# A change to a kernel

A Trainium2 kernel in Tile. Each change is traced through the code before it is run; then its result is given, and at the end why.

## The inputs

From the reference program:

~~~python
kernel_name = 'mk_seq_postln_d2_jaxref_r4_4921a9'
~~~

The reference program's inputs, by name, type and shape:

~~~text
L0_attn_x: float32 [8, 512, 256]
L0_attn_conv_w: float32 [3, 256, 4]
L0_attn_conv_b: float32 [3, 256]
L0_attn_wr_w: float32 [3, 256, 256]
L0_attn_wr_b: float32 [3, 256]
L0_attn_wi_w: float32 [3, 256, 256]
L0_attn_wi_b: float32 [3, 256]
L0_attn_log_a: float32 [3, 256]
L0_attn_wo_w: float32 [3, 256, 256]
L0_attn_norm_w: float32 [3, 256]
L0_attn_norm_out_w: float32 [256]
L0_ffn_Wg: float32 [256, 8]
L0_ffn_W1: float32 [8, 256, 512]
L0_ffn_W2: float32 [8, 512, 256]
L1_attn_Wq: float32 [256, 256]
L1_attn_Wk: float32 [256, 256]
L1_attn_Wv: float32 [256, 256]
L1_attn_rel_table: float32 [511, 16]
L1_attn_gamma: float32 [256]
L1_attn_beta: float32 [256]
L1_ffn_router_w: float32 [256, 16]
L1_ffn_router_b: float32 [16]
L1_ffn_w1: float32 [16, 256, 512]
L1_ffn_b1: float32 [16, 512]
L1_ffn_w2: float32 [16, 512, 256]
L1_ffn_b2: float32 [16, 256]
~~~

## The kernel

This version passes the check below. Parts that the changes do not touch are left out, as marked.

~~~python
import math
from contextlib import ExitStack
import numpy as np
import concourse.bass as bass
import concourse.tile as tile
from concourse import mybir
from concourse.masks import make_identity
F32 = mybir.dt.float32
I32 = mybir.dt.int32
AF = mybir.ActivationFunctionType
ALU = mybir.AluOpType
AX = mybir.AxisListType
PSUM = bass.MemoryType.PSUM
P = 128
B, S, D = 8, 512, 256
T = B * S
NC = T // P
DC = D // P
NL, KCONV = 3, 4
F = 512
FC = F // P
E0, E1, TOPK = 8, 16, 4
CAP = T // E0
H, HD, HP = 16, 16, 32
LN_EPS, RMS_EPS, ATT_EPS = 1e-5, 1e-6, 1e-3
LOG_LO, CUM_LO = math.log(1e-7), -80.0
CB, WRB, WIB, LA, NW, NPAR = 4, 5, 6, 7, 8, 9
def layernorm(nc, pool, dst, src, n, eps, name):
    st = pool.tile([P, n, 6], F32, tag=f"ln_st{n}", name=f"st_{name}")
    mv = pool.tile([P, n, 2], F32, tag=f"ln_mv{n}", name=f"mv_{name}")
    rs = pool.tile([P, n], F32, tag=f"ln_rs{n}", name=f"rs_{name}")
    for c in range(n):
        nc.vector.bn_stats(st[:, c, :], src[:, c, :])
    for c in range(n):
        nc.vector.bn_aggr(mv[:, c, :], st[:, c, :])
    nc.scalar.activation(rs, mv[:, :, 1], AF.Sqrt, bias=eps)
    nc.vector.reciprocal(rs, rs)
    for c in range(n):
        nc.vector.tensor_scalar(
            dst[:, c, :], src[:, c, :], mv[:, c, 0:1], rs[:, c : c + 1],
            ALU.subtract, ALU.mult,
        )
def transpose_tokens(nc, psum, tag, ident, xT, x_tok, group):
    for dc in range(DC):
        ps = psum.tile([P, 4 * P], F32, tag=tag, name=f"tp_{group}_{dc}")
        for j in range(4):
            nc.tensor.transpose(
                ps[:, j * P : (j + 1) * P],
                x_tok[:, group * 4 + j, dc * P : (dc + 1) * P],
                ident,
            )
        dst = xT[:, dc, group * 4 * P : (group + 1) * 4 * P]
        if dc == 0:
            nc.vector.tensor_copy(dst, ps)
        else:
            nc.scalar.copy(dst, ps)
def recurrent_layers(tc, x_tok, xT, ident, eps6, eps5, a):
    nc = tc.nc
    NB = 2
    W = NB * S
    NCH = W // P
    with ExitStack() as ctx:
        wp = ctx.enter_context(tc.tile_pool(name="rw", bufs=1))
        big = ctx.enter_context(tc.tile_pool(name="rbig", bufs=2))
        sm = ctx.enter_context(tc.tile_pool(name="rsm", bufs=2))
        psA = ctx.enter_context(tc.tile_pool(name="rpsA", bufs=2, space=PSUM))
        psB = ctx.enter_context(tc.tile_pool(name="rpsB", bufs=2, space=PSUM))
        psT = ctx.enter_context(tc.tile_pool(name="rpsT", bufs=2, space=PSUM))
        par = wp.tile([P, NL, DC, NPAR], F32, name="par")
# ... lines 70 to 76 left out
        for n in ("wr", "wi", "wo"):
            w[n] = wp.tile([P, NL, DC, D], F32, name=n)
# ... lines 79 to 82 left out
        nwb = wp.tile([P, D], F32, name="nwb")
        nc.scalar.dma_start(nwb, a["nw_last"].partition_broadcast(P))
        nob = wp.tile([P, D], F32, name="nob")
# ... lines 86 to 91 left out
        ones = wp.tile([P, 1], F32, name="ones")
        nc.vector.memset(ones, 1.0)
        hb = wp.tile([P, NL, DC, 2], F32, name="hb")
        nc.vector.tensor_scalar_mul(hb, par[:, :, :, WRB : WIB + 1], 0.5)
        la = par[:, :, :, LA]
        sp = wp.tile([P, NL, DC], F32, name="sp")
        lin = wp.tile([P, NL, DC], F32, name="lin")
# ... lines 99 to 102 left out
        nc.scalar.activation(sp, sp, AF.Ln, bias=ones)
        nc.vector.tensor_add(sp, sp, lin)
        nc.vector.tensor_scalar_max(sp, sp, 1e-30)
        neg4 = wp.tile([P, NL, DC], F32, name="neg4")
        pos4 = wp.tile([P, NL, DC], F32, name="pos4")
        neg8 = wp.tile([P, NL, DC], F32, name="neg8")
        mlim = wp.tile([P, NL, DC], F32, name="mlim")
        clim = wp.tile([P, NL, DC], F32, name="clim")
# ... lines 111 to 116 left out
        for l in range(NL):
            for q in range(T // W):
                tg = f"{l}_{q}"
                xc = big.tile([P, DC, W], F32, tag="xc", name=f"xc_{tg}")
# ... lines 121 to 132 left out
                R = big.tile([P, DC, W], F32, tag="R", name=f"R_{tg}")
                I = big.tile([P, DC, W], F32, tag="I", name=f"I_{tg}")
                for g, (wn, dst) in enumerate((("wr", R), ("wi", I))):
                    for oc in range(DC):
                        ps = psA.tile([P, W], F32, tag="gate", name=f"gate_{tg}_{g}_{oc}")
# ... lines 138 to 149 left out
                Q = big.tile([P, DC, W], F32, tag="Q", name=f"Q_{tg}")
                C = big.tile([P, DC, W], F32, tag="C", name=f"C_{tg}")
                En = big.tile([P, DC, W], F32, tag="E", name=f"E_{tg}")
# ... lines 153 to 177 left out
                for dc in range(DC):
                    for b in range(NB):
                        at = slice(b * S, (b + 1) * S)
                        nc.vector.tensor_tensor_scan(
                            En[:, dc, at], ones.to_broadcast([P, S]), I[:, dc, at],
                            0.0, ALU.mult, ALU.add,
                        )
                nc.gpsimd.tensor_mul(En, En, C)
                Y = big.tile([P, NCH, D], F32, tag="Y", name=f"Y_{tg}")
                ss = sm.tile([P, NCH], F32, tag="ss", name=f"ss_{tg}")
                for c in range(0, NCH, 2):
                    ps = psB.tile([P, 2, D], F32, tag="wo", name=f"wo_{tg}_{c}")
                    for j in range(2):
                        for dc in range(DC):
                            nc.tensor.matmul(
                                ps[:, j, :],
                                En[:, dc, (c + j) * P : (c + j + 1) * P],
# ... lines 195 to 199 left out
                    for j in range(2):
                        junk = sm.tile([P, D], F32, tag="junk", name=f"junk_{tg}_{c}_{j}")
                        nc.scalar.activation(
                            junk, Y[:, c + j, :], AF.Square, accum_out=ss[:, c + j : c + j + 1]
                        )
                nc.scalar.activation(ss, ss, AF.Sqrt, bias=eps6, scale=1.0 / D)
                nc.vector.reciprocal(ss, ss)
                if l < NL - 1:
                    for c in range(NCH):
                        nc.vector.tensor_scalar_mul(Y[:, c, :], Y[:, c, :], ss[:, c : c + 1])
                    for dc in range(DC):
                        for g in range(NCH // 4):
                            ps = psT.tile([P, 512], F32, tag="tp", name=f"tp_{tg}_{dc}_{g}")
                            for j in range(4):
                                nc.tensor.transpose(
                                    ps[:, j * P : (j + 1) * P],
                                    Y[:, 4 * g + j, dc * P : (dc + 1) * P],
                                    ident,
                                )
                            nc.scalar.mul(
                                xT[:, dc, q * W + g * 512 : q * W + (g + 1) * 512],
                                ps, par[:, l, dc, NW : NW + 1],
                            )
                    continue
                ss2 = sm.tile([P, NCH], F32, tag="ss2", name=f"ss2_{tg}")
                for c in range(NCH):
                    nc.vector.scalar_tensor_tensor(
                        Y[:, c, :], Y[:, c, :], ss[:, c : c + 1], nwb, ALU.mult, ALU.mult
                    )
                    junk = sm.tile([P, D], F32, tag="junk", name=f"junk2_{tg}_{c}")
                    nc.scalar.activation(
                        junk, Y[:, c, :], AF.Square, accum_out=ss2[:, c : c + 1]
                    )
                nc.scalar.activation(ss2, ss2, AF.Sqrt, bias=eps6, scale=1.0 / D)
                nc.vector.reciprocal(ss2, ss2)
                for c in range(NCH):
                    nc.vector.scalar_tensor_tensor(
                        Y[:, c, :], Y[:, c, :], ss2[:, c : c + 1], nob, ALU.mult, ALU.mult
                    )
                xs = x_tok[:, q * NCH : (q + 1) * NCH, :]
                nc.gpsimd.tensor_add(xs, xs, Y)
                layernorm(nc, sm, xs, xs, NCH, eps5, tg)
def experts(tc, ctx, pools, x_tok, xT, w1, w2, n, gate, bias=None):
    nc = tc.nc
    wp, hp, psH, psO = pools
    TB = 512
    for e in range(n):
        w1s = wp.tile([P, DC, F], F32, tag="w1", name=f"w1_{e}")
        nc.sync.dma_start(w1s, w1[e].rearrange("(dc p) f -> p dc f", p=P))
        w2s = wp.tile([P, FC, D], F32, tag="w2", name=f"w2_{e}")
        nc.sync.dma_start(w2s, w2[e].rearrange("(fc p) d -> p fc d", p=P))
        for t in range(T // TB):
            hT = hp.tile([P, FC, TB], F32, tag="hT", name=f"hT_{e}_{t}")
            for fc in range(FC):
                ps = psH.tile([P, TB], F32, tag="h", name=f"h_{e}_{t}_{fc}")
                for dc in range(DC):
                    nc.tensor.matmul(
                        ps,
                        w1s[:, dc, fc * P : (fc + 1) * P],
                        xT[:, dc, t * TB : (t + 1) * TB],
                        start=(dc == 0),
                        stop=(dc == DC - 1),
                    )
                if bias is None:
                    nc.scalar.activation(hT[:, fc, :], ps, AF.Gelu)
                else:
                    nc.scalar.activation(
                        hT[:, fc, :], ps, AF.Gelu, bias=bias[:, e * FC + fc : e * FC + fc + 1]
                    )
            for c2 in range(TB // P // 2):
                po = psO.tile([P, 2, D], F32, tag="o", name=f"o_{e}_{t}_{c2}")
                for j in range(2):
                    cl = 2 * c2 + j
                    for fc in range(FC):
                        nc.tensor.matmul(
                            po[:, j, :],
                            hT[:, fc, cl * P : (cl + 1) * P],
                            w2s[:, fc, :],
                            start=(fc == 0),
                            stop=(fc == FC - 1),
                        )
                for j in range(2):
                    c = t * (TB // P) + 2 * c2 + j
                    nc.vector.scalar_tensor_tensor(
                        x_tok[:, c, :], po[:, j, :], gate(e, c), x_tok[:, c, :],
                        ALU.mult, ALU.add,
                    )
def expert_choice_gates(nc, rp, psR, ident, x_tok_T, a, G):
    NS = NC // 2
    wg = rp.tile([P, DC, E0], F32, name="wg")
    nc.sync.dma_start(wg, a["Wg"].rearrange("(dc p) e -> p dc e", p=P))
    blk = rp.tile([P, P], F32, name="blk")
    nc.sync.dma_start(blk, a["c_blk"])
    low = rp.tile([P, P], F32, name="low")
    nc.sync.dma_start(low, a["c_low"])
    lg = psR.tile([P, NC, E0], F32, tag="r", name="lg0")
    for c in range(NC):
        for dc in range(DC):
# ... lines 298 to 301 left out
    ex = rp.tile([P, NC, E0], F32, name="ex0")
    st = rp.tile([P, NC], F32, name="st0")
# ... lines 304 to 308 left out
    pr = rp.tile([P, 2, E0, NS], F32, name="pr0")
# ... lines 310 to 315 left out
    pt_ps = psR.tile([P, 2 * P], F32, tag="r", name="pt_ps")
# ... lines 317 to 320 left out
    pt = rp.tile([P, 2 * P], F32, name="pt")
    nc.vector.tensor_copy(pt, pt_ps)
    thr = rp.tile([P, 1], I32, name="thr")
    nc.vector.memset(thr, 0)
    for bit in range(29, -1, -1):
        cand = rp.tile([P, 1], I32, tag="cand", bufs=2, name=f"cand{bit}")
        nc.vector.tensor_single_scalar(cand, thr, 1 << bit, ALU.bitwise_or)
        hit = rp.tile([P, 2 * P], F32, tag="hit", bufs=2, name=f"hit{bit}")
        cnt = rp.tile([P, 1], F32, tag="cnt", bufs=2, name=f"cnt{bit}")
# ... lines 330 to 332 left out
        tot = psR.tile([P, 1], F32, tag="r", name=f"tot{bit}")
        nc.tensor.matmul(tot, blk, cnt, start=True, stop=True)
        ge = rp.tile([P, 1], I32, tag="ge", bufs=2, name=f"ge{bit}")
# ... lines 336 to 340 left out
    sel = rp.tile([P, 2 * P], F32, name="sel")
    eq = rp.tile([P, 2 * P], F32, name="eq")
    rank = rp.tile([P, 2 * P], F32, name="rank")
    ngt = rp.tile([P, 1], F32, name="ngt")
    left = rp.tile([P, 1], F32, name="left")
    one = rp.tile([P, 1], F32, name="one")
    nc.vector.memset(one, 1.0)
    nc.vector.tensor_scalar(sel, pt, thr_f, None, ALU.is_gt, ALU.add, accum_out=ngt)
# ... lines 349 to 352 left out
    before = psR.tile([P, 1], F32, tag="r", name="before")
    nc.tensor.matmul(before, blk, ngt, start=True, stop=False)
# ... lines 355 to 358 left out
    sl_ps = psR.tile([P, 2 * P], F32, tag="r", name="sl_ps")
# ... lines 360 to 363 left out
    sl = rp.tile([P, 2, E0, NS], F32, name="sl")
    nc.vector.tensor_copy(sl.rearrange("p j e s -> p (j e s)"), sl_ps)
    desc = rp.tile([P, E0, NS], F32, name="desc")
    for e in range(E0):
        nc.vector.memset(desc[:, e, :], float(E0 - e))
    for jh in range(2):
        Sj, Pj, Gj = sl[:, jh], pr[:, jh], G[:, jh]
        def across(op, src, dst):
            nc.vector.tensor_reduce(dst, src.rearrange("p e s -> p s e"), AX.X, op)
        def spread(v):
            return v.unsqueeze(1).to_broadcast([P, E0, NS])
        top = rp.tile([P, NS], F32, tag="top", bufs=2, name=f"top{jh}")
        wgt = rp.tile([P, NS], F32, tag="wgt", bufs=2, name=f"wgt{jh}")
# ... lines 377 to 385 left out
def expert_choice_layer(tc, x_tok, xT, ident, eps5, a):
    nc = tc.nc
    with ExitStack() as ctx:
        rp = ctx.enter_context(tc.tile_pool(name="m0r", bufs=1))
        wp = ctx.enter_context(tc.tile_pool(name="m0w", bufs=2))
        hp = ctx.enter_context(tc.tile_pool(name="m0h", bufs=3))
        sm = ctx.enter_context(tc.tile_pool(name="m0s", bufs=2))
        psR = ctx.enter_context(tc.tile_pool(name="m0psR", bufs=2, space=PSUM))
        psH = ctx.enter_context(tc.tile_pool(name="m0psH", bufs=3, space=PSUM))
        psO = ctx.enter_context(tc.tile_pool(name="m0psO", bufs=3, space=PSUM))
        for g in range(NC // 4):
            transpose_tokens(nc, psH, "h", ident, xT, x_tok, g)
        G = rp.tile([P, 2, E0, NC // 2], F32, name="G0")
        expert_choice_gates(nc, rp, psR, ident, xT, a, G)
        def gate(e, c):
            return G[:, c % 2, e, c // 2 : c // 2 + 1]
        experts(tc, ctx, (wp, hp, psH, psO), x_tok, xT, a["W1"], a["W2"], E0, gate)
# ... lines 403 to 405 left out
def attention_layer(tc, x_tok, xT, ident, eps5, eps3, a):
    nc = tc.nc
    NQ = S // P
    VW = HD + 1
    with ExitStack() as ctx:
        wp = ctx.enter_context(tc.tile_pool(name="aw", bufs=1))
        qk = ctx.enter_context(tc.tile_pool(name="aqk", bufs=2))
        pp = ctx.enter_context(tc.tile_pool(name="ap", bufs=10))
        sm = ctx.enter_context(tc.tile_pool(name="as", bufs=2))
        wq = wp.tile([P, DC, H * HP], F32, name="wq")
        nc.sync.dma_start(wq, a["Wq"].rearrange("(dc p) o -> p dc o", p=P))
        wk = wp.tile([P, DC, H * HP], F32, name="wk")
        nc.sync.dma_start(wk, a["Wk"].rearrange("(dc p) o -> p dc o", p=P))
        wv = wp.tile([P, DC, D], F32, name="wv")
        nc.sync.dma_start(wv, a["Wv"].rearrange("(dc p) o -> p dc o", p=P))
        bt = wp.tile([P, 8, P], F32, name="bt")
        nc.sync.dma_start(bt, a["bt"].rearrange("p (i y) -> p i y", i=8))
        gam = wp.tile([P, D], F32, name="gam")
        nc.sync.dma_start(gam, a["gamma"].partition_broadcast(P))
        bet = wp.tile([P, D], F32, name="bet")
        nc.sync.dma_start(bet, a["beta"].partition_broadcast(P))
        krow = wp.tile([P, 1], F32, name="krow")
        nc.sync.dma_start(krow, a["c_krow"])
        V = wp.tile([P, NC, H, VW], F32, name="V")
        AO = wp.tile([P, NC, D], F32, name="AO")
        nc.gpsimd.memset(V[:, :, :, HD : HD + 1], 1.0)
        with ExitStack() as pre:
            psT = pre.enter_context(tc.tile_pool(name="apsT", bufs=3, space=PSUM))
            psV = pre.enter_context(tc.tile_pool(name="apsV", bufs=3, space=PSUM))
            for g in range(NC // 4):
                transpose_tokens(nc, psT, "t", ident, xT, x_tok, g)
                for c in range(4 * g, 4 * g + 4, 2):
                    ps = psV.tile([P, 2, D], F32, tag="o", name=f"v_{c}")
# ... lines 439 to 447 left out
            for h in range(H):
                bh = sm.tile([P, 7, 8, HD], F32, tag="bh", name=f"bh_{h}")
# ... lines 450 to 453 left out
                ps = psV.tile([P, NQ, B, HD], F32, tag="o", name=f"bv_{h}")
# ... lines 455 to 468 left out
        psA = ctx.enter_context(tc.tile_pool(name="apsA", bufs=3, space=PSUM))
        psB = ctx.enter_context(tc.tile_pool(name="apsB", bufs=3, space=PSUM))
        psO = ctx.enter_context(tc.tile_pool(name="apsO", bufs=1, space=PSUM))
        psM = ctx.enter_context(tc.tile_pool(name="apsM", bufs=1, space=PSUM))
        po = psO.tile([P, S], F32, name="po")
        nc.vector.memset(po, 0.0)
        nmx = [wp.tile([P, NQ, 4, HP], F32, name=f"nmx{i}") for i in range(2)]
# ... lines 476 to 479 left out
        def proj(u, n):
            b, g = units[u]
            wt = (wq, wk)[n]
            ps = psM.tile([P, S], F32, tag="m", name=f"qk_{u}_{n}")
# ... lines 484 to 488 left out
            if n == 0:
                qTs[u] = qk.tile([P, S], F32, tag="qT", name=f"qT_{u}")
                nc.scalar.mul(qTs[u], ps, D ** -0.5)
            else:
                kTs[u] = qk.tile([P, S], F32, tag="kT", bufs=3, name=f"kT_{u}")
                nc.scalar.activation(kTs[u], ps, AF.Identity, bias=krow)
        def scores(u, i):
            qc, pair = i // 2, i % 2
            for h4 in (2 * pair, 2 * pair + 1):
                r = slice(h4 * HP, (h4 + 1) * HP)
                ps = psA.tile([P, S], F32, tag="s", name=f"s_{u}_{i}_{h4}")
                nc.tensor.matmul(
                    ps, qTs[u][r, qc * P : (qc + 1) * P], kTs[u][r, :], start=True, stop=True
                )
                nc.vector.tensor_reduce(
                    nmx[u % 2][:, qc, h4, HD : HD + 1], ps, AX.X, ALU.max, negate=True
                )
        def maxima(u):
            ps = psM.tile([P, S], F32, tag="m", name=f"mx_{u}")
            for qc in range(NQ):
                nc.tensor.transpose(
                    ps[:, qc * P : (qc + 1) * P],
                    nmx[u % 2][:, qc].rearrange("p h r -> p (h r)"), ident,
                )
            qAs[u] = qk.tile([P, S], F32, tag="qA", name=f"qA_{u}")
            nc.vector.tensor_add(qAs[u], qTs[u], ps)
        def expo(u, i):
            kc, pair = i // 2, 1 - i % 2
            for h4 in (2 * pair, 2 * pair + 1):
                r = slice(h4 * HP, (h4 + 1) * HP)
                ps = psB.tile([P, S], F32, tag="t", name=f"t_{u}_{i}_{h4}")
                nc.tensor.matmul(
                    ps, kTs[u][r, kc * P : (kc + 1) * P], qAs[u][r, :], start=True, stop=True
                )
                pes[u, kc, h4] = pp.tile([P, S], F32, tag="pe", name=f"pe_{u}_{kc}_{h4}")
                nc.scalar.activation(pes[u, kc, h4], ps, AF.Exp)
        def weigh(u, kc):
            b, g = units[u]
            for h4 in range(4):
                nc.tensor.matmul(
                    po[h4 * HP : h4 * HP + VW, :], V[:, b * NQ + kc, 4 * g + h4, :],
                    pes.pop((u, kc, h4)), start=(kc == 0), stop=(kc == NQ - 1),
                )
        def finish(u):
            b, g = units[u]
            oT = qk.tile([P, S], F32, tag="oT", name=f"oT_{u}")
            nc.scalar.copy(oT, po)
            ps = psM.tile([P, NQ, 4, HP], F32, tag="m", name=f"ot_{u}")
            for qc in range(NQ):
                nc.tensor.transpose(
                    ps[:, qc].rearrange("p h r -> p (h r)"), oT[:, qc * P : (qc + 1) * P], ident
                )
            den = sm.tile([P, NQ * 4], F32, tag="den", name=f"den_{u}")
            psf = ps.rearrange("p q h r -> p (q h) r")
            nc.vector.reciprocal(den, psf[:, :, HD])
            on = sm.tile([P, NQ, 4, HD], F32, tag="on", name=f"on_{u}")
            nc.vector.tensor_mul(
                on.rearrange("p q h d -> p (q h) d"), psf[:, :, :HD],
                den.unsqueeze(2).to_broadcast([P, NQ * 4, HD]),
            )
            dst = AO[:, b * NQ : (b + 1) * NQ, g * 4 * HD : (g + 1) * 4 * HD]
            nc.gpsimd.tensor_add(dst, dst, on.rearrange("p q h d -> p q (h d)"))
        U = len(units)
        proj(0, 0)
        proj(0, 1)
        for t in range(8 * U + 24):
# ... lines 555 to 568 left out
            if 0 <= v < U and j == 0:
                finish(v)
        for g in range(NC // 8):
            ao = AO[:, g * 8 : (g + 1) * 8, :]
            xs = x_tok[:, g * 8 : (g + 1) * 8, :]
            layernorm(nc, sm, ao, ao, 8, eps3, f"ao_{g}")
            nc.vector.tensor_mul(ao, ao, gam.unsqueeze(1).to_broadcast([P, 8, D]))
            nc.gpsimd.tensor_add(xs, xs, bet.unsqueeze(1).to_broadcast([P, 8, D]))
            nc.vector.tensor_add(xs, xs, ao)
            layernorm(nc, sm, xs, xs, 8, eps5, f"ax_{g}")
def token_choice_gates(nc, rp, psR, xT, a, C):
    wr = rp.tile([P, DC, E1], F32, name="wr1")
    nc.sync.dma_start(wr, a["router_w"].rearrange("(dc p) e -> p dc e", p=P))
    rb = rp.tile([P, E1], F32, name="rb1")
    nc.sync.dma_start(rb, a["router_b"].partition_broadcast(P))
    lg = psR.tile([P, NC, E1], F32, tag="r", name="lg1")
    for c in range(NC):
        for dc in range(DC):
            nc.tensor.matmul(
                lg[:, c, :], xT[:, dc, c * P : (c + 1) * P], wr[:, dc, :],
                start=(dc == 0), stop=(dc == DC - 1),
            )
    pr = rp.tile([P, NC, E1], F32, name="pr1")
    st = rp.tile([P, NC], F32, name="st1")
    def spread(v):
        return v.unsqueeze(2).to_broadcast([P, NC, E1])
    nc.vector.tensor_add(pr, lg, rb.unsqueeze(1).to_broadcast([P, NC, E1]))
    nc.vector.reduce_max(st, pr, AX.X)
    nc.vector.tensor_sub(pr, pr, spread(st))
    nc.scalar.activation(pr, pr, AF.Exp)
    nc.vector.reduce_sum(st, pr, AX.X)
    nc.vector.reciprocal(st, st)
    nc.vector.tensor_mul(pr, pr, spread(st))
    desc = rp.tile([P, E1], F32, name="desc1")
    for e in range(E1):
        nc.vector.memset(desc[:, e : e + 1], float(E1 - e))
    rest = rp.tile([P, NC, E1], F32, name="rest1")
    hot = rp.tile([P, NC, E1], F32, name="hot1")
    nc.vector.tensor_copy(rest, pr)
    for k in range(TOPK):
        nc.vector.reduce_max(st, rest, AX.X)
        nc.vector.tensor_tensor(hot, rest, spread(st), ALU.is_equal)
        nc.vector.tensor_mul(hot, hot, desc.unsqueeze(1).to_broadcast([P, NC, E1]))
        nc.vector.reduce_max(st, hot, AX.X)
        nc.vector.tensor_tensor(hot, hot, spread(st), ALU.is_equal)
        nc.vector.scalar_tensor_tensor(rest, hot, -4.0, rest, ALU.mult, ALU.add)
    nc.vector.scalar_tensor_tensor(pr, rest, 0.0, pr, ALU.is_lt, ALU.mult)
    nc.vector.reduce_sum(st, pr, AX.X)
    nc.vector.reciprocal(st, st)
    nc.vector.tensor_mul(C, pr, spread(st))
def token_choice_layer(tc, x_tok, xT, ident, eps5, a, out):
    nc = tc.nc
    with ExitStack() as ctx:
        rp = ctx.enter_context(tc.tile_pool(name="m1r", bufs=1))
        wp = ctx.enter_context(tc.tile_pool(name="m1w", bufs=2))
        hp = ctx.enter_context(tc.tile_pool(name="m1h", bufs=3))
        sm = ctx.enter_context(tc.tile_pool(name="m1s", bufs=2))
        psR = ctx.enter_context(tc.tile_pool(name="m1psR", bufs=2, space=PSUM))
        psH = ctx.enter_context(tc.tile_pool(name="m1psH", bufs=3, space=PSUM))
        psO = ctx.enter_context(tc.tile_pool(name="m1psO", bufs=3, space=PSUM))
        b1 = rp.tile([P, E1 * FC], F32, name="b1")
        nc.sync.dma_start(b1, a["b1"])
        b2 = rp.tile([E1, D], F32, name="b2")
        nc.sync.dma_start(b2, a["b2"])
        for g in range(NC // 4):
            transpose_tokens(nc, psH, "h", ident, xT, x_tok, g)
        C = rp.tile([P, NC, E1], F32, name="C1")
        token_choice_gates(nc, rp, psR, xT, a, C)
        for g in range(NC // 4):
            ps = psR.tile([E1, 4 * P], F32, tag="r", name=f"ct_ps{g}")
            for j in range(4):
                nc.tensor.transpose(ps[:, j * P : (j + 1) * P], C[:, 4 * g + j, :], ident)
            ct = rp.tile([E1, 4 * P], F32, tag="ct", bufs=2, name=f"ct_{g}")
            nc.vector.tensor_copy(ct, ps)
            for c2 in range(2):
                po = psO.tile([P, 2, D], F32, tag="o", name=f"b2_{g}_{c2}")
                for j in range(2):
                    r = (2 * c2 + j) * P
                    nc.tensor.matmul(po[:, j, :], ct[:, r : r + P], b2, start=True, stop=True)
                c = 4 * g + 2 * c2
                nc.vector.tensor_add(x_tok[:, c : c + 2, :], x_tok[:, c : c + 2, :], po)
        def gate(e, c):
            return C[:, c, e : e + 1]
        experts(tc, ctx, (wp, hp, psH, psO), x_tok, xT, a["w1"], a["w2"], E1, gate, b1)
        for g in range(NC // 4):
            xs = x_tok[:, g * 4 : (g + 1) * 4, :]
            layernorm(nc, sm, xs, xs, 4, eps5, f"m1_{g}")
            nc.sync.dma_start(
                out[g * 4 * P : (g + 1) * 4 * P, :].rearrange("(c p) d -> p c d", p=P), xs
            )
def block(tc, a, out, stages=4):
    nc = tc.nc
    with tc.tile_pool(name="const", bufs=1) as cp:
        ident = cp.tile([P, P], F32, name="ident")
        make_identity(nc, ident)
        eps = {}
        for n, v in (("eps5", LN_EPS), ("eps6", RMS_EPS), ("eps3", ATT_EPS)):
            eps[n] = cp.tile([P, 1], F32, name=n)
            nc.vector.memset(eps[n], v)
        x_tok = cp.tile([P, NC, D], F32, name="x_tok")
        xT = cp.tile([P, DC, T], F32, name="xT")
        recurrent_layers(tc, x_tok, xT, ident, eps["eps6"], eps["eps5"], a)
        if stages > 1:
            expert_choice_layer(tc, x_tok, xT, ident, eps["eps5"], a)
        if stages > 2:
            attention_layer(tc, x_tok, xT, ident, eps["eps5"], eps["eps3"], a)
        if stages > 3:
            token_choice_layer(tc, x_tok, xT, ident, eps["eps5"], a, out)
        else:
            nc.sync.dma_start(out.rearrange("(c p) d -> p c d", p=P), x_tok)
def layouts(i):
    con = np.ascontiguousarray
    i = {k: np.asarray(v) for k, v in i.items()}
    m = {}
    x = i["L0_attn_x"].reshape(T, D)
    m["x"], m["xT"] = con(x), con(x.T)
    chan = lambda v: v.reshape(NL, DC, P, -1).transpose(2, 0, 1, 3)
    m["par"] = con(np.concatenate(
        [chan(i["L0_attn_" + n]) for n in ("conv_w", "conv_b", "wr_b", "wi_b", "log_a", "norm_w")],
        axis=3,
    ))
    for n in ("wr", "wi", "wo"):
        m[n] = con(i[f"L0_attn_{n}_w"].transpose(0, 2, 1))
    m["nw_last"], m["nw_out"] = con(i["L0_attn_norm_w"][NL - 1]), i["L0_attn_norm_out_w"]
    m["Wg"], m["W1"], m["W2"] = i["L0_ffn_Wg"], i["L0_ffn_W1"], i["L0_ffn_W2"]
    for n in ("Wq", "Wk"):
        w = np.zeros((D, H, HP), i["L1_attn_" + n].dtype)
        w[:, :, :HD] = i["L1_attn_" + n].reshape(D, H, HD)
        m[n] = w.reshape(D, H * HP)
    m["Wv"], m["gamma"], m["beta"] = i["L1_attn_Wv"], i["L1_attn_gamma"], i["L1_attn_beta"]
    tab = i["L1_attn_rel_table"]
    row = 8 * np.arange(P)[None, None, :] + 7 + np.arange(8)[:, None, None] - np.arange(8)[None, :, None]
    m["bt"] = con(tab[np.minimum(row, tab.shape[0] - 1)].transpose(0, 3, 1, 2).reshape(P, 8 * P))
    m["router_w"], m["router_b"] = i["L1_ffn_router_w"], i["L1_ffn_router_b"]
    m["w1"], m["w2"] = i["L1_ffn_w1"], i["L1_ffn_w2"]
    m["b1"] = con(i["L1_ffn_b1"].reshape(E1 * FC, P).T)
    m["b2"] = i["L1_ffn_b2"]
    p = np.arange(P)
    same = (p[:, None] // 16) == (p[None, :] // 16)
    m["c_krow"] = (p % HP == HD).astype(np.float32).reshape(P, 1)
    m["c_blk"] = same.astype(np.float32)
    m["c_low"] = (same & (p[:, None] < p[None, :])).astype(np.float32)
    return m
def kernel(**inputs):
    import concourse.bacc as bacc
    from concourse.bass_utils import run_bass_kernel_spmd
    nc = bacc.Bacc("TRN2", target_bir_lowering=False, num_devices=1)
    arrays, aps = {}, {}
    for name, v in layouts(inputs).items():
        arrays[f"in_{name}"] = np.ascontiguousarray(v)
        aps[name] = nc.dram_tensor(
            f"in_{name}", v.shape, mybir.dt.from_np(v.dtype), kind="ExternalInput"
        ).ap()
    out = nc.dram_tensor("out", (T, D), F32, kind="ExternalOutput").ap()
    with tile.TileContext(nc) as tc:
        block(tc, aps, out)
    r = run_bass_kernel_spmd(nc, [arrays], core_ids=[0])
    return r.results[0]["out"].reshape(B, S, D)
~~~

## The check

Each version is built for the chip and then run in the instruction-level simulator with its race detector on. The run must end, and the outputs must be finite and agree with the reference within bounds. A version can fail by a data race, a semaphore race, a deadlock, NaN or inf, wrong values, a read of memory that it has not written, or a refusal by the build. The simulator fills memory that was never written with NaN and refuses most reads of bytes that still belong to an earlier tile. Tile gives a tile its slot at its first write; tiles of one tag take their slots in the order in which the code first writes them, while other ready work may be reordered; a deadlock over slots is found when the kernel is built. The race detector takes semaphore waits and drains, with what follows from them, as order. Queue order serves between TensorE's matmuls and transposes, except in the row-tile case below; on another engine it does not order a compute instruction's write after an earlier compute instruction's read, whatever the distance. It also counts as data races, when nothing orders them, two engines on one PSUM bank and 32-partition quadrant, reads included; two matmuls from different row tiles of one tiling mode into one bank and quadrant; and two Pool instructions in which different Q7 cores both read or both write the same 16 partitions, the cores being counted from each operand's start partition. A wait on an engine's compute instruction covers its earlier compute instructions. Most reads of SBUF or PSUM bytes last written under another tensor's name are refused, padding included.

## Change 1, to the kernel above

~~~diff
--- before.py
+++ after.py
@@ -24,7 +24,12 @@
 H, HD, HP = 16, 16, 32
 LN_EPS, RMS_EPS, ATT_EPS = 1e-5, 1e-6, 1e-3
 LOG_LO, CUM_LO = math.log(1e-7), -80.0
-CB, WRB, WIB, LA, NW, NPAR = 4, 5, 6, 7, 8, 9
+CB, WRB, WIB, LA, NRM, NPAR = 4, 5, 6, 7, 8, 9
+RW = D + E1 + 4
+NT1 = (T * TOPK + E1 * (P - 1)) // P
+LT = T + P
+NW = 3
+WPK = DC * F + FC * D + FC + 4
 def layernorm(nc, pool, dst, src, n, eps, name):
     st = pool.tile([P, n, 6], F32, tag=f"ln_st{n}", name=f"st_{name}")
     mv = pool.tile([P, n, 2], F32, tag=f"ln_mv{n}", name=f"mv_{name}")
@@ -218,7 +223,7 @@
                                 )
                             nc.scalar.mul(
                                 xT[:, dc, q * W + g * 512 : q * W + (g + 1) * 512],
-                                ps, par[:, l, dc, NW : NW + 1],
+                                ps, par[:, l, dc, NRM : NRM + 1],
                             )
                     continue
                 ss2 = sm.tile([P, NCH], F32, tag="ss2", name=f"ss2_{tg}")
@@ -576,85 +581,270 @@
             nc.gpsimd.tensor_add(xs, xs, bet.unsqueeze(1).to_broadcast([P, 8, D]))
             nc.vector.tensor_add(xs, xs, ao)
             layernorm(nc, sm, xs, xs, 8, eps5, f"ax_{g}")
-def token_choice_gates(nc, rp, psR, xT, a, C):
-    wr = rp.tile([P, DC, E1], F32, name="wr1")
-    nc.sync.dma_start(wr, a["router_w"].rearrange("(dc p) e -> p dc e", p=P))
-    rb = rp.tile([P, E1], F32, name="rb1")
-    nc.sync.dma_start(rb, a["router_b"].partition_broadcast(P))
-    lg = psR.tile([P, NC, E1], F32, tag="r", name="lg1")
-    for c in range(NC):
-        for dc in range(DC):
-            nc.tensor.matmul(
-                lg[:, c, :], xT[:, dc, c * P : (c + 1) * P], wr[:, dc, :],
-                start=(dc == 0), stop=(dc == DC - 1),
-            )
-    pr = rp.tile([P, NC, E1], F32, name="pr1")
-    st = rp.tile([P, NC], F32, name="st1")
-    def spread(v):
-        return v.unsqueeze(2).to_broadcast([P, NC, E1])
-    nc.vector.tensor_add(pr, lg, rb.unsqueeze(1).to_broadcast([P, NC, E1]))
-    nc.vector.reduce_max(st, pr, AX.X)
-    nc.vector.tensor_sub(pr, pr, spread(st))
-    nc.scalar.activation(pr, pr, AF.Exp)
-    nc.vector.reduce_sum(st, pr, AX.X)
-    nc.vector.reciprocal(st, st)
-    nc.vector.tensor_mul(pr, pr, spread(st))
-    desc = rp.tile([P, E1], F32, name="desc1")
-    for e in range(E1):
-        nc.vector.memset(desc[:, e : e + 1], float(E1 - e))
-    rest = rp.tile([P, NC, E1], F32, name="rest1")
-    hot = rp.tile([P, NC, E1], F32, name="hot1")
-    nc.vector.tensor_copy(rest, pr)
-    for k in range(TOPK):
-        nc.vector.reduce_max(st, rest, AX.X)
-        nc.vector.tensor_tensor(hot, rest, spread(st), ALU.is_equal)
-        nc.vector.tensor_mul(hot, hot, desc.unsqueeze(1).to_broadcast([P, NC, E1]))
-        nc.vector.reduce_max(st, hot, AX.X)
-        nc.vector.tensor_tensor(hot, hot, spread(st), ALU.is_equal)
-        nc.vector.scalar_tensor_tensor(rest, hot, -4.0, rest, ALU.mult, ALU.add)
-    nc.vector.scalar_tensor_tensor(pr, rest, 0.0, pr, ALU.is_lt, ALU.mult)
-    nc.vector.reduce_sum(st, pr, AX.X)
-    nc.vector.reciprocal(st, st)
-    nc.vector.tensor_mul(C, pr, spread(st))
-def token_choice_layer(tc, x_tok, xT, ident, eps5, a, out):
+def token_choice_layer(tc, x_ext, xT, ident, eps5, a, out):
     nc = tc.nc
+    G = 8
+    x_tok = x_ext[:, :, :D]
     with ExitStack() as ctx:
         rp = ctx.enter_context(tc.tile_pool(name="m1r", bufs=1))
-        wp = ctx.enter_context(tc.tile_pool(name="m1w", bufs=2))
+        gp = ctx.enter_context(tc.tile_pool(name="m1g", bufs=2))
         hp = ctx.enter_context(tc.tile_pool(name="m1h", bufs=3))
         sm = ctx.enter_context(tc.tile_pool(name="m1s", bufs=2))
-        psR = ctx.enter_context(tc.tile_pool(name="m1psR", bufs=2, space=PSUM))
+        psX = ctx.enter_context(tc.tile_pool(name="m1psX", bufs=2, space=PSUM))
         psH = ctx.enter_context(tc.tile_pool(name="m1psH", bufs=3, space=PSUM))
         psO = ctx.enter_context(tc.tile_pool(name="m1psO", bufs=3, space=PSUM))
-        b1 = rp.tile([P, E1 * FC], F32, name="b1")
-        nc.sync.dma_start(b1, a["b1"])
+        dram = ctx.enter_context(tc.tile_pool(name="m1d", bufs=1, space=bass.MemoryType.DRAM))
+        rows = dram.tile([E1 * LT + P, RW], F32, name="rows1")
+        acc = [dram.tile([T + P, D], F32, name=f"acc{i}") for i in range(2)]
+        wr = rp.tile([P, DC, E1], F32, name="wr1")
+        nc.sync.dma_start(wr, a["router_w"].rearrange("(dc p) e -> p dc e", p=P))
+        rb = rp.tile([P, E1], F32, name="rb1")
+        nc.sync.dma_start(rb, a["router_b"].partition_broadcast(P))
         b2 = rp.tile([E1, D], F32, name="b2")
         nc.sync.dma_start(b2, a["b2"])
+        tri = rp.tile([P, P], F32, name="tri")
+        nc.sync.dma_start(tri, a["c_tri"])
+        iot = rp.tile([P, E1], F32, name="iot")
+        nc.sync.dma_start(iot, a["c_iota"].partition_broadcast(P))
+        off = rp.tile([P, E1], F32, name="off")
+        nc.vector.tensor_scalar_mul(off, iot, float(LT))
+        ones = rp.tile([P, P], F32, name="ones1")
+        nc.vector.memset(ones, 1.0)
+        zero = rp.tile([P, D], F32, name="zero1")
+        nc.vector.memset(zero, 0.0)
+        for c in range(NC + 1):
+            nc.sync.dma_start(acc[1][c * P : (c + 1) * P, :], zero)
+        nc.sync.dma_start(acc[0][T : T + P, :], zero)
+        nc.gpsimd.memset(x_ext[:, :, D + E1 :], 0.0)
+        ids = x_ext[:, :, D + E1 : D + E1 + 1].bitcast(I32)
+        nc.gpsimd.iota(ids, pattern=[[P, NC], [0, 1]], base=0, channel_multiplier=1)
+        none = rp.tile([P, RW], F32, name="none")
+        nc.gpsimd.memset(none, 0.0)
+        nc.gpsimd.iota(
+            none[:, D + E1 : D + E1 + 1].bitcast(I32), pattern=[[0, 1]], base=T, channel_multiplier=1
+        )
+        nc.sync.dma_start(rows[E1 * LT :, :], none)
+        run = rp.tile([P, G + 1, E1], F32, name="run")
+        nc.vector.memset(run[:, 0, :], 0.0)
+        scat = []
+        for g in range(NC // G):
+            cs = slice(g * G, (g + 1) * G)
+            for h in range(G // 4):
+                transpose_tokens(nc, psH, "h", ident, xT, x_tok, g * G // 4 + h)
+            lg = psX.tile([P, G, E1], F32, tag="x", name=f"lg1_{g}")
+            for j in range(G):
+                c = g * G + j
+                for dc in range(DC):
+                    nc.tensor.matmul(
+                        lg[:, j, :], xT[:, dc, c * P : (c + 1) * P], wr[:, dc, :],
+                        start=(dc == 0), stop=(dc == DC - 1),
+                    )
+            pr = gp.tile([P, G, E1], F32, tag="pr", name=f"pr1_{g}")
+            st = gp.tile([P, G], F32, tag="st", name=f"st1_{g}")
+            def spread(v):
+                return v.unsqueeze(2).to_broadcast([P, G, E1])
+            nc.vector.tensor_add(pr, lg, rb.unsqueeze(1).to_broadcast([P, G, E1]))
+            nc.vector.reduce_max(st, pr, AX.X)
+            nc.vector.tensor_sub(pr, pr, spread(st))
+            nc.scalar.activation(pr, pr, AF.Exp)
+            nc.vector.reduce_sum(st, pr, AX.X)
+            nc.vector.reciprocal(st, st)
+            nc.vector.tensor_mul(pr, pr, spread(st))
+            m8 = gp.tile([P, G, 8], F32, tag="m8", name=f"m8_{g}")
+            i8 = gp.tile([P, G, 8], mybir.dt.uint32, tag="i8", name=f"i8_{g}")
+            for j in range(G):
+                nc.vector.max(m8[:, j, :], pr[:, j, :])
+                nc.vector.max_index(i8[:, j, :], m8[:, j, :], pr[:, j, :])
+            fi = gp.tile([P, G, TOPK], F32, tag="fi", name=f"fi_{g}")
+            nc.vector.tensor_copy(fi, i8[:, :, :TOPK])
+            hot = gp.tile([P, G * TOPK, E1], F32, tag="hot", name=f"hot_{g}")
+            nc.vector.tensor_tensor(
+                hot, iot.unsqueeze(1).to_broadcast([P, G * TOPK, E1]),
+                fi.rearrange("p g k -> p (g k)").unsqueeze(2).to_broadcast([P, G * TOPK, E1]),
+                ALU.is_equal,
+            )
+            M = gp.tile([P, G, E1], F32, tag="M", name=f"M_{g}")
+            nc.vector.tensor_reduce(
+                M, hot.rearrange("p (g k) e -> p g e k", k=TOPK), AX.X, ALU.add
+            )
+            C = x_ext[:, cs, D : D + E1]
+            nc.vector.tensor_mul(pr, pr, M)
+            nc.vector.reduce_sum(st, m8[:, :, :TOPK], AX.X)
+            nc.vector.reciprocal(st, st)
+            nc.vector.tensor_mul(C, pr, spread(st))
+            for j in range(G):
+                nc.vector.tensor_add(run[:, j + 1, :], run[:, j, :], M[:, j, :])
+            rk = psX.tile([P, G, E1], F32, tag="x", name=f"rk_{g}")
+            nc.tensor.matmul(rk, tri, M, start=True, stop=False)
+            nc.tensor.matmul(rk, ones, run[:, :G, :], start=False, stop=True)
+            nc.vector.tensor_add(pr, rk, off.unsqueeze(1).to_broadcast([P, G, E1]))
+            nc.vector.tensor_copy(run[:, 0, :], run[:, G, :])
+            nc.vector.tensor_mul(
+                hot.rearrange("p (g k) e -> p g k e", k=TOPK),
+                hot.rearrange("p (g k) e -> p g k e", k=TOPK),
+                pr.unsqueeze(2).to_broadcast([P, G, TOPK, E1]),
+            )
+            nc.vector.reduce_sum(fi.rearrange("p g k -> p (g k)"), hot, AX.X)
+            slot = gp.tile([P, G, TOPK], I32, tag="slot", name=f"slot_{g}")
+            nc.vector.tensor_copy(slot, fi)
+            for j in range(G):
+                for k in range(TOPK):
+                    ins = nc.gpsimd.indirect_dma_start(
+                        out=rows[:, :],
+                        out_offset=bass.IndirectOffsetOnAxis(ap=slot[:, j, k : k + 1], axis=0),
+                        in_=x_ext[:, g * G + j, :], in_offset=None,
+                        bounds_check=E1 * LT - 1, oob_is_err=False,
+                    )
+                    scat.append(ins)
+            for h in range(G // 4):
+                ps = psX.tile([E1, 4 * P], F32, tag="x", name=f"ct_ps{g}_{h}")
+                for j in range(4):
+                    nc.tensor.transpose(ps[:, j * P : (j + 1) * P], C[:, 4 * h + j, :], ident)
+                ct = gp.tile([E1, 4 * P], F32, tag="ct", name=f"ct_{g}_{h}")
+                nc.vector.tensor_copy(ct, ps)
+                xb = gp.tile([P, 4, D], F32, tag="xb", name=f"xb_{g}_{h}")
+                for c2 in range(2):
+                    po = psO.tile([P, 2, D], F32, tag="o", name=f"b2_{g}_{h}_{c2}")
+                    for j in range(2):
+                        r = (2 * c2 + j) * P
+                        nc.tensor.matmul(po[:, j, :], ct[:, r : r + P], b2, start=True, stop=True)
+                    c = g * G + 4 * h + 2 * c2
+                    nc.vector.tensor_add(xb[:, 2 * c2 : 2 * c2 + 2, :], x_tok[:, c : c + 2, :], po)
+                c = g * G + 4 * h
+                nc.sync.dma_start(
+                    acc[0][c * P : (c + 4) * P, :].rearrange("(c p) d -> p c d", p=P), xb
+                )
+        nps = psX.tile([P, E1], F32, tag="x", name="n_ps")
+        nc.tensor.matmul(nps, ones, run[:, 0, :], start=True, stop=True)
+        n = rp.tile([P, E1], F32, name="n1")
+        nc.vector.tensor_copy(n, nps)
+        nb_i = rp.tile([P, E1], I32, name="nb_i")
+        nc.vector.tensor_scalar_add(nb_i, n, float(P - 1))
+        nc.vector.tensor_single_scalar(nb_i, nb_i, 7, ALU.logical_shift_right)
+        nb = rp.tile([P, E1], F32, name="nb")
+        nc.vector.tensor_copy(nb, nb_i)
+        cum = rp.tile([P, E1], F32, name="cum")
+        nc.vector.tensor_tensor_scan(cum, ones[:, :E1], nb, 0.0, ALU.mult, ALU.add)
+        tno = rp.tile([P, NT1], F32, name="tno")
+        nc.sync.dma_start(tno, a["c_tile"].partition_broadcast(P))
+        pno = rp.tile([P, 1], F32, name="pno")
+        nc.sync.dma_start(pno, a["c_part"])
+        def by_t(v):
+            return v.unsqueeze(1).to_broadcast([P, NT1, E1])
+        def by_e(v):
+            return v.unsqueeze(2).to_broadcast([P, NT1, E1])
+        end = rp.tile([P, E1], I32, name="end1")
+        nc.vector.scalar_tensor_tensor(end, n, pno, off, ALU.add, ALU.add)
+        for e in range(E1):
+            nc.gpsimd.indirect_dma_start(
+                out=rows[:, :],
+                out_offset=bass.IndirectOffsetOnAxis(ap=end[:, e : e + 1], axis=0),
+                in_=none, in_offset=None, bounds_check=E1 * LT - 1, oob_is_err=False,
+            )
+        big = rp.tile([P, NT1, E1], F32, name="big1")
+        et = rp.tile([P, NT1], F32, name="et")
+        blk = rp.tile([P, NT1], F32, name="blk1")
+        nc.vector.tensor_tensor(big, by_t(cum), by_e(tno), ALU.is_le)
+        nc.vector.reduce_sum(et, big, AX.X)
+        nc.vector.tensor_mul(big, big, by_t(nb))
+        nc.vector.reduce_sum(blk, big, AX.X)
+        nc.vector.tensor_sub(blk, tno, blk)
+        tab = rp.tile([P, NT1, 4], I32, name="tab")
+        nc.vector.memset(tab, 1)
+        nc.vector.tensor_scalar_mul(blk, blk, float(P))
+        nc.vector.scalar_tensor_tensor(blk, et, float(LT), blk, ALU.mult, ALU.add)
+        nc.vector.tensor_scalar_min(tab[:, :, 0], blk, float(E1 * LT))
+        nc.vector.tensor_scalar(tab[:, :, 1], et, float(P), float(E1 * P - P), ALU.mult, ALU.min)
+        nc.vector.tensor_tensor(
+            tab[:, NW:, 2], et[:, NW:], et[:, : NT1 - NW], ALU.not_equal
+        )
+        ws = [rp.tile([P, WPK], F32, name=f"ws{i}") for i in range(NW)]
+        xgs, regs, hTs = {}, {}, {}
+        def load(t):
+            base, wrow, new = (
+                nc.values_load_multi_w_load_instructions(
+                    tab[0:1, t, n : n + 1], engines=[mybir.EngineType.SP], min_val=0, max_val=hi,
+                    skip_runtime_bounds_check_because="clamped where the table is made",
+                )[1][0]
+                for n, hi in enumerate((E1 * LT, E1 * P - P, 1))
+            )
+            xg = hp.tile([P, RW], F32, tag="xg", bufs=4, name=f"xg_{t}")
+            nc.sync.dma_start(xg, rows[bass.ds(base, P), :])
+            nc.sync.dma_start(
+                ws[t % NW], a["w_pack"].rearrange("e p f -> (e p) f")[bass.ds(wrow, P), :],
+                cond=new,
+            )
+            xgs[t] = xg
+        def turn(t):
+            xg = xgs[t]
+            ps = psX.tile([P, DC, P], F32, tag="x", name=f"xp_{t}")
+            for dc in range(DC):
+                nc.tensor.transpose(ps[:, dc, :], xg[:, dc * P : (dc + 1) * P], ident)
+            xq = hp.tile([P, DC, P], F32, tag="xq", name=f"xq_{t}")
+            nc.vector.tensor_copy(xq, ps)
+            xgs[t] = (xg, xq)
+        def first(t):
+            xg, xq = xgs[t]
+            w = ws[t % NW]
+            ps = psH.tile([P, FC, P], F32, tag="h", name=f"h_{t}")
+            hT = hp.tile([P, FC, P], F32, tag="hT", name=f"hT_{t}")
+            for fc in range(FC):
+                for dc in range(DC):
+                    o = dc * F + fc * P
+                    nc.tensor.matmul(
+                        ps[:, fc, :], w[:, o : o + P], xq[:, dc, :],
+                        start=(dc == 0), stop=(dc == DC - 1),
+                    )
+                o = DC * F + FC * D + fc
+                nc.scalar.activation(hT[:, fc, :], ps[:, fc, :], AF.Gelu, bias=w[:, o : o + 1])
+            hTs[t] = hT
+        def second(t):
+            xg, _ = xgs.pop(t)
+            hT = hTs.pop(t)
+            w = ws[t % NW]
+            ps = psO.tile([P, D], F32, tag="o", name=f"o_{t}")
+            for fc in range(FC):
+                o = DC * F + fc * D
+                nc.tensor.matmul(
+                    ps, hT[:, fc, :], w[:, o : o + D], start=(fc == 0), stop=(fc == FC - 1)
+                )
+            gt = sm.tile([P, 1], F32, tag="gt", bufs=4, name=f"gt_{t}")
+            junk = sm.tile([P, E1], F32, tag="junk", name=f"junk_{t}")
+            nc.vector.scalar_tensor_tensor(
+                junk, iot, et[:, t : t + 1], xg[:, D : D + E1], ALU.is_equal, ALU.mult,
+                accum_out=gt,
+            )
+            y = hp.tile([P, D], F32, tag="y", bufs=4, name=f"y_{t}")
+            nc.vector.tensor_scalar_mul(y, ps, gt)
+            nc.gpsimd.indirect_dma_start(
+                out=acc[t % 2][:, :],
+                out_offset=bass.IndirectOffsetOnAxis(ap=xg[:, D + E1 : D + E1 + 1].bitcast(I32), axis=0),
+                in_=y, in_offset=None, compute_op=ALU.add,
+            )
+        for t in range(3):
+            load(t)
+        turn(0)
+        for t in range(NT1 + 1):
+            if t < NT1:
+                first(t)
+            if t + 1 < NT1:
+                turn(t + 1)
+            if t > 0:
+                second(t - 1)
+                if t + 2 < NT1:
+                    load(t + 2)
         for g in range(NC // 4):
-            transpose_tokens(nc, psH, "h", ident, xT, x_tok, g)
-        C = rp.tile([P, NC, E1], F32, name="C1")
-        token_choice_gates(nc, rp, psR, xT, a, C)
-        for g in range(NC // 4):
-            ps = psR.tile([E1, 4 * P], F32, tag="r", name=f"ct_ps{g}")
-            for j in range(4):
-                nc.tensor.transpose(ps[:, j * P : (j + 1) * P], C[:, 4 * g + j, :], ident)
-            ct = rp.tile([E1, 4 * P], F32, tag="ct", bufs=2, name=f"ct_{g}")
-            nc.vector.tensor_copy(ct, ps)
-            for c2 in range(2):
-                po = psO.tile([P, 2, D], F32, tag="o", name=f"b2_{g}_{c2}")
-                for j in range(2):
-                    r = (2 * c2 + j) * P
-                    nc.tensor.matmul(po[:, j, :], ct[:, r : r + P], b2, start=True, stop=True)
-                c = 4 * g + 2 * c2
-                nc.vector.tensor_add(x_tok[:, c : c + 2, :], x_tok[:, c : c + 2, :], po)
-        def gate(e, c):
-            return C[:, c, e : e + 1]
-        experts(tc, ctx, (wp, hp, psH, psO), x_tok, xT, a["w1"], a["w2"], E1, gate, b1)
-        for g in range(NC // 4):
-            xs = x_tok[:, g * 4 : (g + 1) * 4, :]
-            layernorm(nc, sm, xs, xs, 4, eps5, f"m1_{g}")
+            ys = []
+            for i in range(2):
+                yt = hp.tile([P, 4, D], F32, tag=f"f{i}", name=f"f{i}_{g}")
+                nc.sync.dma_start(
+                    yt, acc[i][g * 4 * P : (g + 1) * 4 * P, :].rearrange("(c p) d -> p c d", p=P)
+                )
+                ys.append(yt)
+            nc.gpsimd.tensor_add(ys[0], ys[0], ys[1])
+            layernorm(nc, sm, ys[0], ys[0], 4, eps5, f"m1_{g}")
             nc.sync.dma_start(
-                out[g * 4 * P : (g + 1) * 4 * P, :].rearrange("(c p) d -> p c d", p=P), xs
+                out[g * 4 * P : (g + 1) * 4 * P, :].rearrange("(c p) d -> p c d", p=P), ys[0]
             )
 def block(tc, a, out, stages=4):
     nc = tc.nc
@@ -665,7 +855,8 @@
         for n, v in (("eps5", LN_EPS), ("eps6", RMS_EPS), ("eps3", ATT_EPS)):
             eps[n] = cp.tile([P, 1], F32, name=n)
             nc.vector.memset(eps[n], v)
-        x_tok = cp.tile([P, NC, D], F32, name="x_tok")
+        x_ext = cp.tile([P, NC, RW], F32, name="x_ext")
+        x_tok = x_ext[:, :, :D]
         xT = cp.tile([P, DC, T], F32, name="xT")
         recurrent_layers(tc, x_tok, xT, ident, eps["eps6"], eps["eps5"], a)
         if stages > 1:
@@ -673,7 +864,7 @@
         if stages > 2:
             attention_layer(tc, x_tok, xT, ident, eps["eps5"], eps["eps3"], a)
         if stages > 3:
-            token_choice_layer(tc, x_tok, xT, ident, eps["eps5"], a, out)
+            token_choice_layer(tc, x_ext, xT, ident, eps["eps5"], a, out)
         else:
             nc.sync.dma_start(out.rearrange("(c p) d -> p c d", p=P), x_tok)
 def layouts(i):
@@ -700,11 +891,19 @@
     row = 8 * np.arange(P)[None, None, :] + 7 + np.arange(8)[:, None, None] - np.arange(8)[None, :, None]
     m["bt"] = con(tab[np.minimum(row, tab.shape[0] - 1)].transpose(0, 3, 1, 2).reshape(P, 8 * P))
     m["router_w"], m["router_b"] = i["L1_ffn_router_w"], i["L1_ffn_router_b"]
-    m["w1"], m["w2"] = i["L1_ffn_w1"], i["L1_ffn_w2"]
-    m["b1"] = con(i["L1_ffn_b1"].reshape(E1 * FC, P).T)
+    m["w_pack"] = con(np.concatenate([
+        i["L1_ffn_w1"].reshape(E1, DC, P, F).transpose(0, 2, 1, 3).reshape(E1, P, DC * F),
+        i["L1_ffn_w2"].reshape(E1, FC, P, D).transpose(0, 2, 1, 3).reshape(E1, P, FC * D),
+        i["L1_ffn_b1"].reshape(E1, FC, P).transpose(0, 2, 1),
+        np.zeros((E1, P, 4), i["L1_ffn_b1"].dtype),
+    ], axis=2))
     m["b2"] = i["L1_ffn_b2"]
     p = np.arange(P)
     same = (p[:, None] // 16) == (p[None, :] // 16)
+    m["c_tri"] = (p[:, None] < p[None, :]).astype(np.float32)
+    m["c_iota"] = np.arange(E1, dtype=np.float32)
+    m["c_tile"] = np.arange(NT1, dtype=np.float32)
+    m["c_part"] = p.astype(np.float32).reshape(P, 1)
     m["c_krow"] = (p % HP == HD).astype(np.float32).reshape(P, 1)
     m["c_blk"] = same.astype(np.float32)
     m["c_low"] = (same & (p[:, None] < p[None, :])).astype(np.float32)
~~~

### Trace

1. Hunks in order.
- Constants: `NW` renamed `NRM`; new `RW` = 256+16+4 = 276, `NT1` = (16384+2032)//128 = 143, `LT` = 4224, `NW` = 3, `WPK` = 1024+1024+4+4 = 2056.
- `recurrent_layers`: `par` index becomes `NRM` (8).
- `token_choice_layer` rewritten: DRAM tiles `rows` [67712, 276], `acc0`, `acc1`; PSUM pools psX (2), psH (3), psO (3); routing by `max`/`max_index`; indirect scatters; table `tab`; register loads; a conditional weight DMA into `ws`; accumulating scatters.
- `block`: `x_tok` becomes a view of `x_ext` [128, 32, 276].
- `layouts`: `w_pack`, `c_tri`, `c_iota`, `c_tile`, `c_part`.

2. Does any other line use `NW` as a `par` column? The printed use is changed. `par` holds conv_w 0..3, conv_b 4, wr_b 5, wi_b 6, log_a 7, norm_w 8, and the printed `par[:, l, dc, NRM : NRM + 1]` is the norm_w read. The left-out lines of `recurrent_layers`, `expert_choice_gates`, `expert_choice_layer` and `proj` are not traced.

3. Does `x_ext` still fit in the earlier layers? It grows by 32×20×4 = 2,560 B per partition. Const: 35,328 + 32,768 + 512 + 96 = 68,704 B.
- Recurrent: rbig holds xc, R, I, Q, C, E, Y at 8,192 B × 2 = 114,688; weights 18,432; nwb and nob 2,048; junk 2,048; small tiles about 2,000. Total about 207,900 B. The Trainium skill's "SBUF — State Buffer" gives about 208 KiB usable, 212,992 B, so about 5,000 B remain. Lines 121–177 may hold more tiles, so the total cannot be completed.
- Attention: wq, wk 8,192; wv 2,048; bt 4,096; gam, bet 2,048; V 34,816; AO 32,768; nmx 4,096; qk 9×2,048 = 18,432; pe 20,480; bh 7,168; on 2,048; small about 700. With const, about 205,600 B, under the limit by about 7,200.

4. Does the new layer fit?
- rp: `big` 143×16×4 = 9,152; `ws` 3×8,224 = 24,672; `tab` 2,288; the rest about 8,000.
- gp: 2×(2,048 hot + 2,048 ct + 4,096 xb + about 1,900) ≈ 20,200.
- hp: xg 4,416, xq 3,072, hT 6,144, y 4,096, f0 and f1 24,576.
- Total with const near 177,000 B.
- PSUM: tag x at most 2,048 B (`ct_ps`), tag h 2,048, tag o 2,048, so 2+3+3 = 8 banks, exactly full. `rows` takes 75 MB of DRAM.

5. Who writes `x_ext` columns 256..275 before the scatter reads `x_ext[:, g*G+j, :]`? Columns 272..275 come from the gpsimd memset, with the ids in 272 from `iota`. Columns 256..271 come from `tensor_mul(C, pr, spread(st))` for the same group. Every byte has a writer under the name `x_ext`, and the memset and iota overlap, so Tile orders them.

6. Is the slot arithmetic right? `rk` = `tri`ᵀ·M counts the lower partitions in the same chunk, and `ones`ᵀ·`run[:, j]` counts all earlier chunks. The first matmul has `start=True` over 128 columns in one bank and the second accumulates. Slot = rank + e×4224 with rank ≤ 4095; values stay below 2^24 and are exact. Indices inside one DMA are unique, because two tokens of one expert have different ranks. `run[:, 0, :]` is overwritten after the matmul reads it, a tracked write-after-read.

7. Are the padding rows written? `end` = n + p + off covers rows n..n+127 of each expert. The largest is 4096+127+15×4224 = 67,583, equal to `bounds_check`. A block load reads at most ceil(n/128)×128 ≤ n+127 rows, so every row read is written. Pad ids are T+p, landing in `acc` rows 4096..4223, which are zeroed in both buffers.

8. Does the tile table stay in range? With every n = 1024, nb = 8 and cum = 8, 16, … 128.
- t = 0: et 0, base 0.
- t = 8: et 1, blk 0, base 4224.
- t = 127: et 15, blk 7.
- t = 128: et 16, blk 0, base 67,584, the `none` block.
- t = 142: clamped to 67,584; wrow clamped to 1920; `iot == 16` never holds, so the gate is 0.

An empty expert has cum equal to its predecessor's and is skipped. The sum of ceil(n/128) is at most 143.

9. Is the `ws` rotation ordered, and is the skip right? `load(t+2)` writes `ws[(t+2)%3]` = `ws[(t-1)%3]` and is issued after `second(t-1)`, its last reader. The flag compares `et[t]` with `et[t-3]`, the previous owner of that buffer. Tiles 0..2 keep the memset value 1, so each `ws` is written before its first read. Whether a skipped `cond` DMA still raises its semaphore, the Trainium skill does not say; a parameter that skipped the increment would hang at `first(3)`.

10. Can the slots deadlock? xg has 4 buffers: before `load(t+2)`, tiles t and t+1 are live and t−1 is released by its scatter, which leaves room. hT holds t and t−1 of 3, xq holds two of 3. For tag x, `rk` follows `lg`, which the `tensor_add` has already released. No cycle forms.

11. Do the accumulating DMAs collide? The Trainium skill's "DMA: Bandwidth & Descriptors" warns that an accumulate loses writes that land beside it, and that indices must be unique within one DMA. Each tile holds distinct tokens or distinct pad rows. The destination is the whole tile `acc[t % 2][:, :]`, so Tile chains tiles t and t+2 and places them after the zeroing and the `xb` stores. The `rows` scatters likewise name all of `rows`. The load `rows[bass.ds(base, P), :]` has a register offset and needs that dependency tracked; nothing printed removes it.

12. Are the new operands legal?
- Each Vector instruction has at most one PSUM input (`lg`, `rk`, `po`, `ps`, `nps`), and GpSimd touches no PSUM.
- The shift has I32 in and out; `tensor_scalar_add` writes exact integers into I32.
- The accumulate is issued from GpSimd, as it must be.
- `ps[:, fc, :]` is read by Gelu while the next group writes the same bank; Tile serializes that pair, and `start` clears bits, not data.
- `xb` reads `x_tok` unmodified, so the scattered rows carry the original input, and the final sum is x + C·b2 + expert outputs.

13. Can SP hold the loaded values? `load` runs 143 times with three `values_load` each, 429 values on SP. Each is used only by the next two DMAs. The loads depend only on `tab`, so they are all ready at once, while their DMAs wait for xg slots and `ws`. If Tile moves this ready work ahead, hundreds of values are live together. The Trainium skill does not give the register count or say how they are freed, so this stays open as a possible build refusal.

14. Weighing. Indices, writers, slots, PSUM count and the printed SBUF totals all close, and no fault is certain from the printed lines. Open risks: register exhaustion or refusal of a new instruction form at build (step 13), the thin SBUF margin (step 3), and untracked dynamic DRAM access (step 11). Step 13 has no closing line: nothing ties a register load to the slot its DMA waits for, and that failure would come at build. The forecast is a build refusal, held with modest confidence, with a pass as the nearest alternative.

Verdict before the run: the build refuses it (chance of passing: 36 in 100).

### Result

The version passed the check.

## Why change 1 passed

A near version read memory that it had not written, or went out of bounds:

~~~text
RuntimeError: Attempt to read data for sbuf tensor x_ext_69 (id: 10) accessed memory that's partially uninitialized
~~~

From that version to this one (the hunks that bear on the fault; 6 others are left out):

~~~diff
--- before.py
+++ after.py
@@ -594,5 +595,5 @@
         psO = ctx.enter_context(tc.tile_pool(name="m1psO", bufs=3, space=PSUM))
         dram = ctx.enter_context(tc.tile_pool(name="m1d", bufs=1, space=bass.MemoryType.DRAM))
-        rows = dram.tile([E1 * T, RW], F32, name="rows1")
+        rows = dram.tile([E1 * LT + P, RW], F32, name="rows1")
         acc = [dram.tile([T + P, D], F32, name=f"acc{i}") for i in range(2)]
         wr = rp.tile([P, DC, E1], F32, name="wr1")
@@ -615,6 +616,13 @@
             nc.sync.dma_start(acc[1][c * P : (c + 1) * P, :], zero)
         nc.sync.dma_start(acc[0][T : T + P, :], zero)
+        nc.gpsimd.memset(x_ext[:, :, D + E1 :], 0.0)
         ids = x_ext[:, :, D + E1 : D + E1 + 1].bitcast(I32)
         nc.gpsimd.iota(ids, pattern=[[P, NC], [0, 1]], base=0, channel_multiplier=1)
+        none = rp.tile([P, RW], F32, name="none")
+        nc.gpsimd.memset(none, 0.0)
+        nc.gpsimd.iota(
+            none[:, D + E1 : D + E1 + 1].bitcast(I32), pattern=[[0, 1]], base=T, channel_multiplier=1
+        )
+        nc.sync.dma_start(rows[E1 * LT :, :], none)
         run = rp.tile([P, G + 1, E1], F32, name="run")
         nc.vector.memset(run[:, 0, :], 0.0)
@@ -726,8 +734,15 @@
         def by_e(v):
             return v.unsqueeze(2).to_broadcast([P, NT1, E1])
+        end = rp.tile([P, E1], I32, name="end1")
+        nc.vector.scalar_tensor_tensor(end, n, pno, off, ALU.add, ALU.add)
+        for e in range(E1):
+            nc.gpsimd.indirect_dma_start(
+                out=rows[:, :],
+                out_offset=bass.IndirectOffsetOnAxis(ap=end[:, e : e + 1], axis=0),
+                in_=none, in_offset=None, bounds_check=E1 * LT - 1, oob_is_err=False,
+            )
         big = rp.tile([P, NT1, E1], F32, name="big1")
         et = rp.tile([P, NT1], F32, name="et")
         blk = rp.tile([P, NT1], F32, name="blk1")
-        left = rp.tile([P, NT1], F32, name="left1")
         nc.vector.tensor_tensor(big, by_t(cum), by_e(tno), ALU.is_le)
         nc.vector.reduce_sum(et, big, AX.X)
~~~

The most exposed access is the routing scatter `in_=x_ext[:, g * G + j, :]`, which reads all `RW` = 276 columns of a chunk. Columns 0..255 come from the earlier layers through `x_tok`, 256..271 from `tensor_mul(C, pr, spread(st))`, and 272 from `iota`. Columns 273..275 have one writer, `nc.gpsimd.memset(x_ext[:, :, D + E1 :], 0.0)`.

The near version lacks that line, and its message names `x_ext_69` as partially uninitialized. The message names the tensor, not the instruction; the reader is likely this scatter, the only printed read that spans those three columns. The deciding rule comes from the check and the message: most reads of unwritten bytes are refused, padding included. The kernel before the change had no such columns, since `x_tok` was exactly `D` wide.

The `none` tile covers the same hazard in DRAM. `nc.sync.dma_start(rows[E1 * LT :, :], none)` fills the spare block at row 67,584, and the `end` scatters fill rows n..n+127 of each expert, so each block load `rows[bass.ds(base, P), :]` finds written rows. Whether the near version would have failed there next is not run.

No arithmetic uses columns 273..275, so that fault concerns the checker. The simulator pass settles nothing about the chip.

The trace in hindsight. Step 5 found the memset and closed the real risk. Step 13 went wrong: "If Tile moves this ready work ahead, hundreds of values are live together." The count, 143×3 = 429, is right, but reordering and register lifetime were assumed, and the step itself says the skill gives neither the register count nor how the values are freed. Step 14 then ranked it first because it "has no closing line", resting the forecast on unknown builder behaviour after stating that no fault was certain. The printed code writes three loads up front and then `load(t + 2)` at most once per trip, after `second(t - 1)`, and each value is consumed inside the same `load`; nothing printed shows a longer life. The build accepted it.

Step 9 left open whether a skipped `cond=new` DMA raises its semaphore; the run ended, so no such hang came. Step 7's 67,583 equals `E1 * LT - 1` on recount. Step 5 asked only about columns 256..275 and answered that rightly; columns 0..255 come through `x_tok`.

To carry over. When a change widens a tile so that whole rows are moved by DMA, list a writer for every column of the row, padding included, and for every destination row that is later loaded back.
